# A change to a kernel

A Trainium2 kernel in raw Bass. Each change is traced through the code before it is run; then its result is given, and at the end why.

## The inputs

The reference program's inputs, by name, type and shape:

~~~text
L0_attn_x: float32 [16, 512, 256]
L0_attn_qkv_w: float32 [256, 768]
L0_attn_qkv_b: float32 [768]
L0_attn_rq_w: float32 [256, 64]
L0_attn_rq_b: float32 [64]
L0_attn_rkv_w: float32 [256, 128]
L0_attn_rkv_b: float32 [128]
L0_attn_rout_w: float32 [64, 256]
L0_attn_rout_b: float32 [256]
L0_attn_out_w: float32 [256, 256]
L0_attn_out_b: float32 [256]
L0_attn_gl_w: float32 [16, 1]
L0_attn_gr_w: float32 [16, 1]
L0_ffn_w_up: float32 [1024, 256]
L0_ffn_w_down: float32 [256, 1024]
~~~

## The kernel

This version passes the check below. Parts that the changes do not touch are left out, as marked.

~~~python
from contextlib import ExitStack
import numpy as np
import concourse.bass as bass
from concourse import mybir
ALU = mybir.AluOpType
ACT = mybir.ActivationFunctionType
F32 = mybir.dt.float32
BF16 = mybir.dt.bfloat16
F16 = mybir.dt.float16
X = mybir.AxisListType.X
RADD = bass.bass_isa.ReduceOp.add
P = 128
NEG = -1.0e30
EPS = 1e-5
B, S, D = 16, 512, 256
H, HD = 16, 16
LH, LHD, LAT = 4, 16, 64
LD = LH * LHD
F = 1024
NB = S // P
KT = D // P
FT = F // P
CHUNK = S // LAT
SCALE = float(HD) ** -0.5
LSCALE = float(LHD) ** -0.5
VW = HD + 2
RW = D + H
PVW = 32
# ... lines 29 to 34 stand in the diff
GT = 32
NG = P // GT
BAND = GT + P
HG = H // 4
NU = HG * NB
NPT = 3
MH = 3
NM = -(-NB * H // MH)
# ... lines 43 to 86 left out
WORK_ALL = order_of_work()
WORK_A = [x for x in WORK_ALL if x[0] in "AT"]
WORK_LAST = [x for x in WORK_ALL if x[0] in "OF"]
# ... lines 90 to 106 left out
        self.i, self.par, self.half = i, par, half
        self.known = isinstance(i, int)
        self.first = self.known and i == 0
# ... lines 110 to 117 left out
def count(s, per, k):
    return s.i * per + (k + 1)
def work_use(s, phase, k):
    if phase in "AT" and s.first:
        at = WORK_A.index((phase, k))
        return at % 2, at // 2
    at = (WORK_LAST if s.last and phase in "OF" else WORK_ALL).index((phase, k))
    slot = at % 2
    before = len(WORK_A[slot::2])
    if phase in "AT":
        before -= WORK_PER[slot]
    return slot, s.i * WORK_PER[slot] + (before + at // 2)
# ... lines 130 to 135 stand in the diff
    for i in range(B):
        body(Seq(i, i % 2, i // 2))
def build(nc, x, qkv_w, qkv_b, rq_w, rq_b, rkv_w, rkv_b, rout_w, rout_b, out_w, out_b, gl_w, gr_w,
          w_up, w_down, out):
    with ExitStack() as ctx:
        def sb(name, shape, dt=F32):
            return ctx.enter_context(nc.sbuf_tensor(name, shape, dt))
        def sem(name):
            return ctx.enter_context(nc.semaphore(name))
# ... lines 145 to 153 left out
        wqk = sb("wqk", [P, KT, 2 * D])
# ... lines 155 to 160 left out
        bqk = sb("bqk", [P, 4])
# ... lines 162 to 164 left out
        bv = sb("bv", [P, H, VW])
        brem = sb("brem", [P, RW])
        bout = sb("bout", [P, D])
        glb = sb("glb", [P, HD])
        grb = sb("grb", [P, HD])
        wup_t = sb("wup_t", [P, KT, F], F16)
        wdn_t = sb("wdn_t", [P, FT, D], F16)
        alpha = sb("alpha", [P, 8])
        xtok = sb("xtok", [P, NB, D])
        xres = sb("xres", [P, NB, D])
        xT = sb("xT", [P, KT, S])
# ... lines 176 to 182 stand in the diff
        lat_bd = sb("lat_bd", [P, LH, LAT])
        rv_bd = sb("rv_bd", [P, 2, 2 * LHD])
        lat_oT = sb("lat_oT", [P, S // 2])
        lat_st = sb("lat_st", [P, 3, NB, LH])
        rem = sb("rem", [P, 2, NB, RW])
        nmax = sb("nmax", [P, NB, H])
        nmaxT = sb("nmaxT", [H, 2, S], BF16)
        Pt = sb("Pt", [P, NPT, 4, 2 * P])
        oT = sb("oT", [P, S])
        o_tok = sb("o_tok", [P, NB, H, VW])
        gate = sb("gate", [P, 5, NB, H])
        ytok = sb("ytok", [P, NB, D])
        stats = sb("stats", [P, NB, 6])
        mv = sb("mv", [P, NB, 2])
        rs = sb("rs", [P, 5, NB])
        x1 = sb("x1", [P, NB, D])
# ... lines 199 to 205 stand in the diff
        xn = mixT[:, :, :].rearrange("p t n -> p (t n)").rearrange("p (b d) -> p b d", b=NB)
        lat_p = Pt[:, 0, :, :].rearrange("p b (h l) -> p b h l", h=LH)
        qk_rest = Pt[:, 1, :, :].rearrange("p a b -> p (a b)").rearrange("p (t n) -> p t n", t=2)
        lat_pT = Pt[:, 2, :, :].rearrange("p b (t n) -> p b t n", t=2)
        h_sum = oT
# ... lines 211 to 222 stand in the diff
        tern = sem("tern")
        tern_T = sem("tern_T")
# ... lines 225 to 233 left out
        w_taken = [sem(f"w_taken{k}") for k in range(2)]
# ... lines 235 to 238 left out
        part0 = sem("part0")
        part1 = sem("part1")
        part2 = sem("part2")
        parts_out = sem("parts_out")
        stacks_in = [sem(f"stacks_in{k}") for k in range(2)]
# ... lines 244 to 261 left out
        var2_ready = sem("var2_ready")
        rstd2_ready = sem("rstd2_ready")
# ... lines 264 to 273 stand in the diff
        ssq_mean = sem("ssq_mean")
        hroot = sem("hroot")
# ... lines 276 to 278 left out
        block = ctx.enter_context(nc.Block())
        def p_bank(bank):
# ... lines 281 to 304 stand in the diff
            (brk[LD:2 * LD, :], rkv_b[0:LD].rearrange("(p a) -> p a", a=1)),
            (brv[:, :], rows_of_all(rkv_b[LD:2 * LD], LD)),
            (bv[:, :, 0:HD], bass.AP(qkv_b.tensor, qkv_b.offset + 2 * D, [[0, P], [HD, H], [1, HD]])),
            (brem[:, 0:D], rows_of_all(rout_b, D)),
            (bout[:, :], rows_of_all(out_b, D)),
            (glb[:, :], rows_of_all(gl_w, HD)),
# ... lines 311 to 316 stand in the diff
            eng.wait_ge(semaphore, value)
            eng.sem_inc(passed, 1)
        @block.sync
        def _(sp):
# ... lines 321 to 324 left out
            def load_x(s):
                if not s.first:
                    for t in range(KT):
                        bank, k = p_use(s.before(), t)
# ... lines 329 to 359 stand in the diff
                    wait_alone(sp, w_taken[slot], k + 1)
                if not s.first:
                    wait_alone(sp, nmax_in[1 - s.par], (s.half + s.par) * 16)
                sp.dma_start(nmax_dram.rearrange("j h n -> h j n"), nmaxT[:, :, :]).then_inc(nmax_out, 16)
                wait_alone(sp, nmax_out, count(s, 1, 0) * 16)
                sp.dma_start(Qs[s.par][MAXR:MAXR + 2, :, :], nmax_dram).then_inc(nmax_in[s.par], 16)
            def store_before(s):
                wait_alone(sp, y_ready, count(s, NB, -1))
                sp.dma_start(of_seq(outs, s.i - 1), ytok[:, :, :]).then_inc(y_out, 16)
# ... lines 369 to 379 left out
            with nc.allow_non_contiguous_dma(reason="bias columns, a few hundred elements"):
                load_x(Seq(0, 0, 0))
                for dst, src in loads:
                    sp.dma_start(dst, src).then_inc(w_in, 16)
                for dst, src in ff_loads:
                    sp.dma_start(dst, src).then_inc(ff_in, 16)
# ... lines 386 to 391 left out
            sp.wait_ge(y_out, 16 * B)
        @block.gpsimd
        def _(pool):
            links = [0]
            def link(ins):
                links[0] += 1
                ins.then_inc(pool_chain, 1)
                pool.wait_ge(pool_chain, links[0])
# ... lines 400 to 415 left out
            for g in range(NG):
                rows = slice(g * GT, (g + 1) * GT)
# ... lines 418 to 426 left out
            for half in range(2):
                rows = slice(half * LD, half * LD + LD)
                link(pool.affine_select(out=diag_mask[rows, :, :], in_=diag_mask[rows, :, :],
                                        compare_op=ALU.is_ge, fill=0.0, base=0,
                                        pattern=[[-LHD, LH], [0, LAT]], channel_multiplier=1))
                link(pool.affine_select(out=diag_mask[rows, :, :], in_=diag_mask[rows, :, :],
                                        compare_op=ALU.is_ge, fill=0.0, base=LHD - 1,
                                        pattern=[[LHD, LH], [0, LAT]], channel_multiplier=-1))
            link(pool.memset(dead[0:1, 0, :], 1.0))
# ... lines 436 to 448 stand in the diff
            exclude_k(0)
            exclude_q(0)
            pool.sem_inc(q_consts, 1)
            def p_step(s, k):
                if QK <= k < QK + 4:
# ... lines 454 to 460 stand in the diff
                pt = Pt[:, u % NPT, :, :]
# ... lines 462 to 470 left out
            def f_step(s, k):
# ... lines 472 to 481 left out
                if UP <= k < END:
                    t = k - UP
                    pool.wait_ge(h_hi_ready, count(s, FT, t))
                    if t >= NR:
                        pool.wait_ge(down_done, count(s, FT, t - NR))
# ... lines 487 to 504 left out
            def add_bias(s, b):
                if b == 0:
                    pool.wait_ge(xres_in, count(s, 1, 0) * 16)
                pool.tensor_tensor(xres[:, b, :], xres[:, b, :], bout[:, :], ALU.add).then_inc(xres_done, 1)
# ... lines 509 to 511 left out
            def body(s):
                for u in range(NU):
# ... lines 514 to 521 stand in the diff
                        f_step(s, k)
                    elif later.exists:
# ... lines 524 to 532 left out
        def _(act):
            def p_step(s, k):
                if k == X_T:
                    for t in range(KT):
                        bank, n = p_use(s, t)
                        act.wait_ge(p_full[bank], n + 1)
                        if not s.first:
# ... lines 540 to 542 left out
                        nc.scalar.activation(xT[:, t, :], p_bank(bank), ACT.Copy).then_inc(p_taken[bank], 1)
                if QK <= k < QK + 4:
                    t = k - QK
# ... lines 546 to 552 stand in the diff
                    t = k - QK - 1
                    bank, n = p_use(s, 2 + t)
                    act.wait_ge(p_taken[bank], n + 1)
                    nc.scalar.activation(parts[:, 1, t, :], qk_rest[:, t % 2, :], ACT.Copy).then_inc(part1, 1)
# ... lines 557 to 562 left out
                if LAT_T <= k < LAT_T + 2:
# ... lines 564 to 566 left out
                    nc.scalar.activation(lat_pT[:, 2 * t:2 * t + 2, :, :].rearrange("p b t n -> p (b t n)"),
                                         p_bank(bank), ACT.Copy).then_inc(p_taken[bank], 1)
# ... lines 569 to 573 left out
            def max_high(s, t):
# ... lines 575 to 578 left out
                nc.scalar.activation(nmaxT[:, 0, 2 * P * t:2 * P * (t + 1)], work[0:H, slot, 0:2 * P],
                                     ACT.Copy).then_inc(nmax_hi, 1)
            def copy_o(s, hg):
                act.wait_ge(pv_done, count(s, NU, NB * hg + NB - 1))
# ... lines 583 to 585 left out
                nc.scalar.activation(oT[:, :], oacc[:, hg % 2, :], ACT.Copy).then_inc(oT_ready, 1)
            def weights(s, u):
# ... lines 588 to 591 left out
                if u == 1 and not s.last:
                    act.wait_ge(part2, count(s.next(), 4, 3))
# ... lines 594 to 598 left out
            def f_step(s, k):
# ... lines 600 to 603 left out
                if k == MIX_T:
                    for t in range(KT):
                        slot, n = work_use(s, "F", t)
                        act.wait_ge(w_full[slot], n + 1)
                        nc.scalar.activation(mixT[:, t, :], work[:, slot, :], ACT.Copy
                                             ).then_inc(w_taken[slot], 1)
# ... lines 610 to 614 left out
                if k == XN_T:
                    for t in range(KT):
                        slot, n = work_use(s, "F", 4 + t)
                        act.wait_ge(w_full[slot], n + 1)
                        nc.scalar.activation(xnT[:, 0, t, :], work[:, slot, :], ACT.Copy).then_inc(xn_hi, 1)
                if UP <= k < END:
                    t = k - UP
                    slot, n = work_use(s, "F", 6 + t)
                    act.wait_ge(w_full[slot], n + 1)
# ... lines 624 to 635 stand in the diff
                    if u < NU:
                        weights(s, u)
# ... lines 638 to 645 left out
                for phase, k in SECOND_HALF:
                    if phase == "F":
                        f_step(s, k)
# ... lines 649 to 654 stand in the diff
                elif phase in ("P0", "P1"):
                    p_step(START[phase], k)
            over_sequences(body)
        @block.vector
        def _(dve):
            links = [0]
            def link(ins):
                links[0] += 1
                ins.then_inc(vec_chain, 1)
# ... lines 664 to 670 stand in the diff
            tmp = ytok[:, 0, :].rearrange("p (h d) -> p h d", h=H)
            gl3 = glb[:, :].unsqueeze(1).to_broadcast([P, H, HD])
            gr3 = grb[:, :].unsqueeze(1).to_broadcast([P, H, HD])
            rem3 = brem[:, 0:D].rearrange("p (h d) -> p h d", h=H)
            wro3 = wro[:, 0:D].rearrange("p (h d) -> p h d", h=H)
            for w3, o in [(wv[:, t, :, 0:HD], wv[:, t, :, HD + 1:VW]) for t in range(KT)] + \
                         [(bv[:, :, 0:HD], bv[:, :, HD + 1:VW])]:
                link(nc.vector.tensor_tensor(tmp, w3, gl3, ALU.mult))
                link(nc.vector.tensor_reduce(o, tmp, X, ALU.add))
            link(nc.vector.tensor_tensor(tmp, rem3, gr3, ALU.mult))
            link(nc.vector.tensor_reduce(brem[:, D:RW], tmp, X, ALU.add))
            link(nc.vector.tensor_tensor(tmp, wro3, gr3, ALU.mult))
            nc.vector.tensor_reduce(wro[:, D:RW], tmp, X, ALU.add).then_inc(prep_done, 1)
            def w_step(j):
                if j == 0:
# ... lines 686 to 691 left out
                    nc.vector.tensor_reduce(alpha[:, 2:4], sums, X, ALU.add).then_inc(alpha_part, 1)
# ... lines 693 to 722 left out
            def p_step(s, k):
# ... lines 724 to 745 left out
                if k == LAT_IN:
# ... lines 747 to 750 left out
                    for i in range(2):
                        rows = slice(i * LD, (i + 1) * LD)
# ... lines 753 to 817 left out
            def f_step(s, k):
# ... lines 819 to 830 left out
                if k == GATE:
# ... lines 832 to 845 left out
                    nc.vector.tensor_scalar(ng, e, -1.0, 1.0, ALU.mult, ALU.add).then_inc(gate_g, 1)
                    sync()
                    for b in range(NB):
                        ins = nc.vector.tensor_tensor(mixed[:, b, :].rearrange("p (h d) -> p h d", h=H),
# ... lines 850 to 858 left out
                if k == OUT:
# ... lines 860 to 862 left out
                    for t in range(2):
                        slot, n = take(2 + t)
                        blocks = slice(2 * t, 2 * t + 2)
                        nc.vector.tensor_tensor(ytok[:, blocks, :].rearrange("p b d -> p (b d)"),
                                                work[:, slot, :],
                                                xres[:, blocks, :].rearrange("p b d -> p (b d)"), ALU.add
                                                ).then_inc(w_taken[slot], 1)
                        dve.wait_ge(w_taken[slot], n + 1)
# ... lines 871 to 878 left out
                    nc.vector.tensor_scalar(rs[:, 3, :], mv[:, :, 1], EPS, None, ALU.add).then_inc(var_ready, 1)
# ... lines 880 to 887 left out
                if k == XN_T:
                    for t in range(KT):
                        slot, n = take(4 + t)
                        dve.wait_ge(xn_hi, count(s, KT, t))
                        nc.vector.tensor_tensor(xnT[:, 1, t, :], work[:, slot, :], xnT[:, 0, t, :], ALU.subtract
                                                ).then_inc(w_taken[slot], 1)
# ... lines 894 to 909 stand in the diff
                                            ).then_inc(w_taken[slot], 1)
                    dve.wait_ge(w_taken[slot], n + 1)
                    dve.sem_inc(ssq_mean, 1)
                    dve.wait_ge(hroot, count(s, 1, 0))
                    done(nc.vector.tensor_scalar(rs[:, 3, :], rs[:, 2, :], 1e-8, None, ALU.add))
                    done(nc.vector.reciprocal(rs[:, 2, :], rs[:, 3, :]))
                    dve.wait_ge(down_done, count(s, FT, FT - 1))
                    for b in range(NB):
                        ins = nc.vector.scalar_tensor_tensor(
                            out=ytok[:, b, :], in0=oacc[:, b // 2, (b % 2) * D:(b % 2 + 1) * D],
# ... lines 920 to 922 left out
            def finish_before(s, u):
# ... lines 924 to 927 left out
                if u == NB:
# ... lines 929 to 933 left out
                    nc.vector.tensor_scalar(rs[:, 3, :], mv[:, :, 1], EPS, None, ALU.add).then_inc(var2_ready, 1)
# ... lines 935 to 970 left out
        def _(pe):
            def w_step(j):
                if j >= 2:
# ... lines 974 to 977 left out
                    for a in range(2):
                        for b in range(2):
                            for c in range(4):
# ... lines 981 to 983 left out
                                mm = nc.tensor.matmul((work, oacc)[a][:, b, c * P:(c + 1) * P], src,
# ... lines 985 to 998 left out
            def product(out, lhs, rhs, n=KT):
                for t in range(n):
                    mm = nc.tensor.matmul(out, lhs(t), rhs(t), start=(t == 0), stop=(t == n - 1))
# ... lines 1002 to 1006 left out
            def p_step(s, k):
                if k == X_T:
                    pe.wait_ge(x_in, count(s, 1, 0) * 16)
                    for t in range(KT):
                        bank = bank_p(s, t)
                        for b in range(NB):
                            mm = nc.tensor.transpose(p_bank(bank)[:, b * P:(b + 1) * P],
                                                     xtok[:, b, t * P:(t + 1) * P], ident[:, :])
                        mm.then_inc(p_full[bank], 1)
                if QK <= k < QK + 4:
                    c = k - QK
                    bank = bank_p(s, 2 + c)
                    for t in range(KT):
                        if c == 0:
                            p_taken_by(s, t)
                        mm = nc.tensor.matmul(p_bank(bank), wqk[:, t, c * P:(c + 1) * P], xT[:, t, :],
                                              start=(t == 0), stop=(t == KT - 1))
                    mm.then_inc(p_full[bank], 1)
                if k == LAT_IN:
                    bank = bank_p(s, R_RQ)
                    for t in range(KT):
                        for i in range(2):
                            mm = nc.tensor.matmul(p_bank(bank)[i * LD:(i + 1) * LD, 0:S // 2], wrq[:, t, :],
# ... lines 1030 to 1038 left out
                    for t in range(KT):
                        for i in range(2):
                            mm = nc.tensor.matmul(p_bank(bank)[i * LAT:(i + 1) * LAT, LAT:LAT + LD],
# ... lines 1042 to 1044 left out
                if k == LAT_SCORES:
# ... lines 1046 to 1048 left out
                    for c in range(2):
                        for i in range(2):
                            rows = slice(i * LD, (i + 1) * LD)
# ... lines 1052 to 1055 left out
                    for i in range(2):
                        for c in range(2):
                            o = p_bank(banks[i])[:, c * LH * LAT:(c + 1) * LH * LAT]
                            mm = nc.tensor.matmul(o.rearrange("p (h l) -> p h l", h=LH), identb[:, :],
                                                  lat_mask[:, 2 * i + c, :].unsqueeze(1).to_broadcast([P, LH, LAT]),
                                                  start=False, stop=(c == 1), skip_group_check=True)
                        mm.then_inc(p_full[banks[i]], 1)
# ... lines 1063 to 1069 left out
                if LAT_T <= k < LAT_T + 2:
                    t = k - LAT_T
                    bank = bank_p(s, R_LT + t)
                    for b in range(2 * t, 2 * t + 2):
                        for c in range(2):
                            q = (b % 2) * 2 + c
                            mm = nc.tensor.transpose(
                                p_bank(bank)[:, q * P:(q + 1) * P],
                                lat_p[:, b, 2 * c:2 * c + 2, :].rearrange("p h l -> p (h l)"), ident[:, :])
                    mm.then_inc(p_full[bank], 1)
                if k == LAT_O:
                    p_taken_by(s, R_LT, R_LT + 1)
                    bank = bank_p(s, R_LO)
                    for i in range(2):
                        for t in range(2):
                            at = i * LD + t * 2 * LHD
                            mm = nc.tensor.matmul(p_bank(bank)[at:at + 2 * LHD, 0:S // 2], rv_bd[:, t, :],
                                                  lat_pT[:, 2 * i:2 * i + 2, t, :], start=True, stop=True)
                    mm.then_inc(p_full[bank], 1)
                if k == REMOTE:
                    p_taken_by(s, R_LO)
                if REMOTE <= k < REMOTE + NB // 2:
                    c = k - REMOTE
                    for i in range(2):
                        rows = slice(i * LD, (i + 1) * LD)
                        bank = bank_p(s, R_REM + c + i * (NB // 2))
                        nc.tensor.matmul(p_bank(bank)[:, 0:RW], lat_oT[rows, c * P:(c + 1) * P], wro[rows, :],
# ... lines 1097 to 1103 stand in the diff
                for i in range(n):
                    b, h = (first + i) // H, (first + i) % H
# ... lines 1106 to 1112 stand in the diff
                    mm = nc.tensor.matmul(o[:, :, 0:NG + 1:NG, :], identb[:, g * GT:(g + 1) * GT],
                                          mask_band[:, :, :].unsqueeze(1).to_broadcast([P, n, 2, GT]),
                                          start=False, stop=True, skip_group_check=True)
                mm.then_inc(w_full[slot], 1)
            def maxima_T(s, t):
                slot, k = work_use(s, "A", T_AFTER[t])
                pe.wait_ge(w_taken[slot], k + 1)
                slot = work_bank(s, "T", t)
                for b in range(2):
                    mm = nc.tensor.transpose(work[0:H, slot, b * P:(b + 1) * P], nmax[:, 2 * t + b, :],
                                             ident[:, :])
                mm.then_inc(w_full[slot], 1)
            def scores_T(s, u):
                q, kk = Qs[s.par], Ks[s.par]
                hg, j = u // NB, u % NB
# ... lines 1128 to 1130 left out
                        pe.wait_ge(p_taken[bank], count(s.next(), P_PER[bank], P_PER[bank] - 1))
                if not (isinstance(k, int) and k == 0):
# ... lines 1133 to 1141 stand in the diff
                if j == 0 and hg < 2 and not s.first:
                    pe.wait_ge(y2_ready, count(s, 1, -1))
                if j == 0 and hg >= 2:
                    pe.wait_ge(oT_ready, count(s, HG, hg - 2))
                pe.wait_ge(masked, count(s, NU, v))
                w = 2 * P if j < NB - 1 else P
                for c in range(4):
                    h = 4 * hg + c
                    mm = nc.tensor.matmul(oacc[c * PVW:(c + 1) * PVW, hg % 2, j * P:j * P + w],
                                          Vp[:, s.par, j, h * VW:h * VW + PVW],
                                          Pt[:, v % NPT, c, 0:w], start=(j == 0), stop=(j == NB - 1),
                                          skip_group_check=True)
                mm.then_inc(pv_done, 1)
            def transpose_o(s, hg):
                pe.wait_ge(oT_ready, count(s, HG, hg))
                slot = work_bank(s, "O", hg)
                for b in range(NB):
                    mm = nc.tensor.transpose(work[:, slot, b * P:(b + 1) * P], oT[:, b * P:(b + 1) * P],
                                             ident[:, :])
                mm.then_inc(w_full[slot], 1)
            def down(s, f):
                pe.wait_ge(h_lo_ready, count(s, FT, f))
                for b in range(NB):
                    for j in range(2):
                        mm = nc.tensor.matmul(oacc[:, b // 2, (b % 2) * D:(b % 2 + 1) * D],
# ... lines 1167 to 1170 left out
                mm.then_inc(down_done, 1)
            def f_step(s, k):
                if k == GATE:
                    transpose_o(s, HG - 1)
                if k == MIX_T:
                    slots = [work_bank(s, "F", t) for t in range(KT)]
                    for b in range(NB):
                        pe.wait_ge(mixed_ready, count(s, NB, b))
                        for t in range(KT):
                            mm = nc.tensor.transpose(work[:, slots[t], b * P:(b + 1) * P],
                                                     mixed[:, b, t * P:(t + 1) * P], ident[:, :])
                            if b == NB - 1:
                                mm.then_inc(w_full[slots[t]], 1)
                if k == OUT:
                    for t in range(KT):
                        slot, n = work_use(s, "F", t)
                        pe.wait_ge(w_taken[slot], n + 1)
                    for c in range(2):
                        slot = work_bank(s, "F", 2 + c)
                        for b in range(2 * c, 2 * c + 2):
                            mm = product(work[:, slot, (b % 2) * D:(b % 2 + 1) * D],
                                         lambda t: mixT[:, t, b * P:(b + 1) * P], lambda t: wout[:, t, :])
                        mm.then_inc(w_full[slot], 1)
                if k == XN_T:
                    slots = [work_bank(s, "F", 4 + t) for t in range(KT)]
                    for b in range(NB):
                        pe.wait_ge(xn_ready, count(s, NB, b))
                        for t in range(KT):
                            mm = nc.tensor.transpose(work[:, slots[t], b * P:(b + 1) * P],
                                                     xn[:, b, t * P:(t + 1) * P], ident[:, :])
                            if b == NB - 1:
                                mm.then_inc(w_full[slots[t]], 1)
                if k == UP:
                    pe.wait_ge(oT_ready, count(s, HG, HG - 1))
                if UP <= k < END:
                    f = k - UP
                    slot = work_bank(s, "F", 6 + f)
                    for part in range(2):
                        for t in range(KT):
                            if f == 0 and part == 0:
                                pe.wait_ge(xn_hi, count(s, KT, t))
                            if f == 0 and part == 1:
                                low_slot, n = work_use(s, "F", 4 + t)
                                pe.wait_ge(w_taken[low_slot], n + 1)
                            mm = nc.tensor.matmul(work[:, slot, :], wup_t[:, t, f * P:(f + 1) * P],
                                                  xnT[:, part, t, :], start=(part == 0 and t == 0),
                                                  stop=(part == 1 and t == KT - 1))
                    mm.then_inc(w_full[slot], 1)
                    if f >= TRAIL:
                        down(s, f - TRAIL)
# ... lines 1221 to 1227 stand in the diff
                                                      ones_col[:, :], start=True, stop=True)
                            mm.then_inc(w_full[slot], 1)
                        down(s, f)
            def body(s):
                pe.wait_ge(nmax_in[s.par], (s.half + 1) * 16)
# ... lines 1233 to 1251 left out
                for phase, k in SECOND_HALF:
                    if phase == "F":
# ... lines 1254 to 1256 left out
            for phase, k in PROLOGUE:
                if phase == "W":
                    w_step(k)
                elif phase in ("P0", "P1"):
                    if (phase, k) == ("P0", X_T):
# ... lines 1262 to 1267 stand in the diff
                    p_step(START[phase], k)
                else:
# ... lines 1270 to 1284 left out
        args.append(nc.dram_tensor(name, a.shape, mybir.dt.from_np(a.dtype), kind="ExternalInput").ap())
# ... lines 1286 to 1289 left out
~~~

## The check

Each version is built for the chip and then run in the instruction-level simulator with its race detector on. The run must end, and the outputs must be finite and agree with the reference within bounds. A version can fail by a data race, a semaphore race, a deadlock, NaN or inf, wrong values, a read of memory that it has not written, or a refusal by the build. The simulator fills memory that was never written with NaN and refuses most reads of bytes that still belong to an earlier tile. The race detector takes semaphore waits and drains, with what follows from them, as order. Queue order serves between TensorE's matmuls and transposes, except in the row-tile case below; on another engine it does not order a compute instruction's write after an earlier compute instruction's read, whatever the distance. It also counts as data races, when nothing orders them, two engines on one PSUM bank and 32-partition quadrant, reads included; two matmuls from different row tiles of one tiling mode into one bank and quadrant; and two Pool instructions in which different Q7 cores both read or both write the same 16 partitions, the cores being counted from each operand's start partition. A wait on an engine's compute instruction covers its earlier compute instructions. Most reads of SBUF or PSUM bytes last written under another tensor's name are refused, padding included.

## Change 1, to the kernel above

~~~diff
--- before.py
+++ after.py
@@ -29,6 +29,7 @@
 QPART = (0, 0, 0, 1, 1, 2)
 KPART = (0, 1, 2, 0, 1, 0)
 ROWS = HD * len(QPART)
+STACKED = 16 * 2 * len(QPART)
 EXC, PAD = ROWS, ROWS + 1
 MAXR = ROWS + 2
 KA, KB = ROWS + 2, ROWS + 4
@@ -130,6 +131,8 @@
 def p_use(s, result):
     at = (P_ORDER_FIRST if s.known and s.i < 2 else P_ORDER).index(result)
     return at % 4, s.i * P_PER[at % 4] + at // 4
+def place_of(h):
+    return h % (H // 2) * 2 + h // (H // 2)
 def score_use(s, u):
     return u % 2, s.i * (NU // 2) + u // 2
 def over_sequences(body):
@@ -176,7 +179,7 @@
         pooled = sb("pooled", [P, KT, LAT])
         parts = sb("parts", [P, 3, 4, S], BF16)
         Qs = [sb(f"Qs{k}", [P, H, S], BF16) for k in range(2)]
-        Ks = [sb(f"Ks{k}", [P, H, P + S], BF16) for k in range(2)]
+        Ks = [sb(f"Ks{k}", [P, P + H * S], BF16) for k in range(2)]
         Vp = sb("Vp", [P, 2, NB, H * VW + PVW - VW])
         rqT = sb("rqT", [P, S // 2])
         rk_sb = sb("rk_sb", [P, LAT])
@@ -199,7 +202,7 @@
         mixT = sb("mixT", [P, KT, S])
         xnT = sb("xnT", [P, 2, KT, S], F16)
         hbuf = sb("hbuf", [P, 2, S])
-        hsq = sb("hsq", [P, 2, S])
+        tern_up = sb("tern_up", [P, 2, S])
         h_hi = sb("h_hi", [P, NR, S], F16)
         h_lo = sb("h_lo", [P, NR, S], F16)
         mixed = x1
@@ -211,12 +214,13 @@
         work = ctx.enter_context(nc.psum_tensor("work", [P, 2, 512], F32))
         scores = ctx.enter_context(nc.psum_tensor("scores", [P, 2, 2, 512], F32))
         oacc = ctx.enter_context(nc.psum_tensor("oacc", [P, 2, 512], F32))
-        parts_dram = nc.dram_tensor("parts_scratch", [3, 2 * D, S], BF16, kind="Internal").ap()
+        parts_dram = nc.dram_tensor("parts_scratch", [3, 2, P, 2 * S], BF16, kind="Internal").ap()
         nmax_dram = nc.dram_tensor("nmax_scratch", [2, H, S], BF16, kind="Internal").ap()
         passed = sem("passed")
         w_in = sem("w_in")
         ff_in = sem("ff_in")
         ones_set = sem("ones_set")
+        wqk_ready = sem("wqk_ready")
         consts = sem("consts")
         alpha_part = sem("alpha_part")
         alpha_all = sem("alpha_all")
@@ -264,10 +268,10 @@
         x1_ready = sem("x1_ready")
         xn_ready = sem("xn_ready")
         xn_hi = sem("xn_hi")
+        h_act = sem("h_act")
         h_sq = sem("h_sq")
         h_hi_ready = sem("h_hi_ready")
         h_lo_ready = sem("h_lo_ready")
-        h_added = sem("h_added")
         down_done = sem("down_done")
         y2_ready = sem("y2_ready")
         y2_vec = sem("y2_vec")
@@ -281,24 +285,27 @@
             return scores[:, bank // 2, bank % 2, :]
         nat_all = Qs[1][:, :, :].rearrange("p h n -> p (h n)").bitcast(F32)
         nat = nat_all[:, 0:FT * D], nat_all[:, FT * D:FT * D + KT * F]
-        ternary = [t[:, :, :].rearrange("p k n -> p (k n)").bitcast(BF16) for t in (hbuf, hsq)]
+        ternary = [t[:, :, :].rearrange("p k n -> p (k n)").bitcast(BF16) for t in (hbuf, tern_up)]
         below = Vp[:, 1, :, :].rearrange("p b n -> p (b n)").bitcast(BF16)[:, 0:FT * D]
+        wqk_raw = xres[:, :, :].rearrange("p b d -> p (b d)").rearrange("p (t n) -> p t n", t=KT)
         def in_pairs(stack):
-            return stack[:, :, :].bitcast(F32)
+            flat = stack[:, :, :].rearrange("p h n -> p (h n)") if len(stack.shape) == 3 else stack[:, :]
+            return flat.bitcast(F32)
+        def in_blocks(rows):
+            return rows.rearrange("p (b c) -> p b c", c=P)
         ONE_PAIR = float(np.array([0x3F803F80], np.uint32).view(np.float32)[0])
         def rows_of_all(v, n):
             return bass.AP(v.tensor, v.offset, [[0, P], [1, n]])
         loads = [
             (nat[0].rearrange("p (t d) -> p t d", t=FT), w_up.rearrange("(t p) d -> p t d", p=P)),
             (nat[1].rearrange("p (t f) -> p t f", t=KT), w_down.rearrange("(t p) f -> p t f", p=P)),
-            (wqk[:, :, :], qkv_w[:, 0:2 * D].rearrange("(t p) n -> p t n", p=P)),
+            (wqk_raw, qkv_w[:, 0:2 * D].rearrange("(t p) n -> p t n", p=P)),
             (wrq[:, :, :], rq_w.rearrange("(t p) n -> p t n", p=P)),
             (wrk[:, :, :], rkv_w[:, 0:LD].rearrange("(t p) n -> p t n", p=P)),
             (wrv[:, :, :], rkv_w[:, LD:2 * LD].rearrange("(t p) n -> p t n", p=P)),
             (wout[:, :, :], out_w.rearrange("(t p) n -> p t n", p=P)),
             (wro[0:LD, 0:D], rout_w),
             (wro[LD:2 * LD, 0:D], rout_w),
-            (bqk[:, :], qkv_b[0:2 * D].rearrange("(t p) -> p t", p=P)),
             (brq[0:LD, :], rq_b.rearrange("(p a) -> p a", a=1)),
             (brq[LD:2 * LD, :], rq_b.rearrange("(p a) -> p a", a=1)),
             (brk[0:LD, :], rkv_b[0:LD].rearrange("(p a) -> p a", a=1)),
@@ -311,6 +318,8 @@
             (grb[:, :], rows_of_all(gr_w, HD)),
         ] + [(wv[:, t, :, 0:HD], qkv_w[t * P:(t + 1) * P, 2 * D:3 * D].rearrange("p (h d) -> p h d", h=H))
              for t in range(KT)]
+        loads += [(bqk[h:P:H // 2, :], qkv_b[0:2 * D].rearrange("(t h d) -> h d t", t=4, d=HD)[h])
+                  for h in range(H // 2)]
         ff_loads, loads = loads[:2], loads[2:]
         W_ALL, W_FF = 16 * len(loads), 16 * len(ff_loads)
         def wait_alone(eng, semaphore, value):
@@ -329,31 +338,32 @@
                         wait_alone(sp, p_full[bank], k + 1)
                 sp.dma_start(xtok[:, :, :], of_seq(xs, s.i)).then_inc(x_in, 16)
             def load_xres(s):
-                if not s.first:
+                if s.first:
+                    wait_alone(sp, wqk_ready, KT)
+                else:
                     for t in range(2):
                         slot, k = work_use(s.before(), "F", 2 + t)
                         wait_alone(sp, w_taken[slot], k + 1)
                 sp.dma_start(xres[:, :, :], of_seq(xs, s.i)).then_inc(xres_in, 16)
             def restack(s):
                 if not s.first:
-                    wait_alone(sp, stacks_in[1 - s.par], (s.half + s.par) * (16 * 2 * len(QPART)))
-                for j in range(3):
-                    wait_alone(sp, (part0, part1, part2)[j], count(s, 4, 3))
-                    sp.dma_start(parts_dram[j].rearrange("(t p) n -> p t n", p=P), parts[:, j, :, :]
-                                 ).then_inc(parts_out, 16)
+                    wait_alone(sp, stacks_in[1 - s.par], (s.half + s.par) * STACKED)
                 if s.known and s.i < 2:
                     wait_alone(sp, q_consts, s.i + 1)
                 else:
                     wait_alone(sp, pv_done, count(s, NU, -NU - 1))
-                wait_alone(sp, parts_out, count(s, 1, 0) * 48)
-                for r in range(len(QPART)):
-                    rows = slice(HD * r, HD * r + HD)
-                    sp.dma_start(Qs[s.par][rows, :, :],
-                                 parts_dram[QPART[r], 0:D].rearrange("(h d) n -> d h n", d=HD)
-                                 ).then_inc(stacks_in[s.par], 16)
-                    sp.dma_start(Ks[s.par][rows, :, P:P + S],
-                                 parts_dram[KPART[r], D:2 * D].rearrange("(h d) n -> d h n", d=HD)
-                                 ).then_inc(stacks_in[s.par], 16)
+                for k in range(2):
+                    for j in range(3):
+                        wait_alone(sp, (part0, part1, part2)[j], count(s, 4, 2 * k + 1))
+                        sp.dma_start(parts_dram[j, k], parts[:, j, 2 * k:2 * k + 2, :].rearrange("p t n -> p (t n)")
+                                     ).then_inc(parts_out, 16)
+                    wait_alone(sp, parts_out, count(s, 2, k) * 48)
+                    for r in range(len(QPART)):
+                        rows = slice(HD * r, HD * r + HD)
+                        stack = Qs[s.par][rows, :, :].rearrange("p h n -> p (h n)") if k == 0 else \
+                            Ks[s.par][rows, P:P + H * S]
+                        sp.dma_start(stack, parts_dram[(QPART, KPART)[k][r], k].rearrange(
+                            "(d h) n -> d (h n)", d=HD)).then_inc(stacks_in[s.par], 16)
             def move_max(s):
                 for t in range(2):
                     slot, k = work_use(s, "T", t)
@@ -436,13 +446,14 @@
             pool.memset(live[0:CHUNK, 0, :], 0.0).then_inc(consts, 1)
             def exclude_k(k):
                 link(pool.memset(in_pairs(Ks[k])[EXC:PAD + 1], 0.0))
-                link(pool.memset(Ks[k][EXC:PAD + 1, :, 0:P], NEG))
-                link(pool.memset(Ks[k][EXC:EXC + 1, :, 0:P], 0.0))
-                link(pool.memset(Ks[k][EXC:EXC + 1, :, :].rearrange("p h (b c) -> p h b c", c=P)[:, :, :, 0:1],
-                                 NEG))
-                link(pool.memset(Ks[k][EXC:EXC + 1, :, 1:2], -NEG))
+                link(pool.memset(in_blocks(Ks[k][EXC:PAD + 1, :])[:, 0:NB * H + 1:NB, :], NEG))
+                link(pool.memset(in_blocks(Ks[k][EXC:EXC + 1, :])[:, 0:NB * H + 1:NB, :], 0.0))
+                link(pool.memset(in_blocks(Ks[k][EXC:EXC + 1, :])[:, :, 0:1], NEG))
+                link(pool.memset(in_blocks(Ks[k][EXC:EXC + 1, :])[:, 0:NB * H + 1:NB, P // 2:P // 2 + 1], -NEG))
             def exclude_q(k):
-                link(pool.memset(in_pairs(Qs[k])[EXC:EXC + 1], 0.0))
+                link(pool.memset(in_pairs(Qs[k])[EXC:PAD + 1], 0.0))
+                link(pool.memset(Qs[k][EXC:PAD + 1, :, 0:P], 1.0))
+                link(pool.memset(Qs[k][EXC:EXC + 1, :, 0:P], 0.0))
                 link(pool.memset(Qs[k][EXC:EXC + 1, :, :].rearrange("p h (b c) -> p h b c", c=P)[:, :, :, 0:1],
                                  1.0))
             pool.wait_ge(ones_set, 1)
@@ -454,7 +465,7 @@
                     t = k - QK
                     pool.wait_ge(part1, count(s, 4, t))
                     if t == 0 and not s.first:
-                        pool.wait_ge(parts_out, count(s, 1, -1) * 48)
+                        pool.wait_ge(parts_out, count(s, 2, -1) * 48)
                     pool.tensor_tensor(parts[:, 2, t, :], qk_rest[:, t % 2, :], parts[:, 1, t, :],
                                        ALU.subtract).then_inc(part2, 1)
             def mask(s, u):
@@ -514,8 +525,8 @@
                     mask(s, u)
                     if u == STAT_AT + NB and not s.first:
                         finish_before(s)
-                    if u % NB == NB - 1:
-                        add_bias(s, u // NB)
+                for b in range(NB):
+                    add_bias(s, b)
                 later = s.second_next()
                 for phase, k in SECOND_HALF:
                     if phase == "F":
@@ -546,7 +557,7 @@
                     bank, n = p_use(s, 2 + t)
                     act.wait_ge(p_full[bank], n + 1)
                     if t == 0 and not s.first:
-                        act.wait_ge(parts_out, count(s, 1, -1) * 48)
+                        act.wait_ge(parts_out, count(s, 2, -1) * 48)
                     nc.scalar.activation(parts[:, 0, t, :], p_bank(bank), ACT.Identity,
                                          bias=bqk[:, t:t + 1]).then_inc(part0, 1)
                 if QK < k <= QK + 4:
@@ -624,12 +635,14 @@
                     if t >= 2:
                         act.wait_ge(h_lo_ready, count(s, FT, t - 2))
                         act.wait_ge(h_sq, count(s, FT, t - 2))
-                    nc.scalar.activation(hbuf[:, t % 2, :], work[:, slot, :], ACT.Gelu
-                                         ).then_inc(w_taken[slot], 1)
-                    act.wait_ge(w_taken[slot], n + 1)
-                    if t >= 3:
-                        act.wait_ge(h_added, count(s, FT - 1, t - 3))
-                    nc.scalar.activation(h_sum[:, :] if t == 0 else hsq[:, t % 2, :], hbuf[:, t % 2, :],
+                    gelu = nc.scalar.activation(hbuf[:, t % 2, :], work[:, slot, :], ACT.Gelu)
+                    if t == 0:
+                        gelu.then_inc(w_taken[slot], 1)
+                        act.wait_ge(w_taken[slot], n + 1)
+                    else:
+                        gelu.then_inc(h_act, 1)
+                        act.wait_ge(h_act, count(s, FT - 1, t - 1))
+                    nc.scalar.activation(h_sum[:, :] if t == 0 else work[:, slot, :], hbuf[:, t % 2, :],
                                          ACT.Square).then_inc(h_sq, 1)
             def body(s):
                 for u in range(FIRST_HALF):
@@ -649,6 +662,10 @@
                     elif later.exists:
                         p_step(later, k)
             act.wait_ge(w_in, W_ALL)
+            for t in range(KT):
+                nc.scalar.activation(wqk[:, t, :].rearrange("p (c d h) -> p c d h", c=4, d=HD),
+                                     wqk_raw[:, t, :].rearrange("p (c h d) -> p c d h", c=4, d=HD),
+                                     ACT.Copy).then_inc(wqk_ready, 1)
             for phase, k in PROLOGUE:
                 if phase == "T":
                     max_high(Seq(0, 0, 0), k)
@@ -664,7 +681,7 @@
                 dve.wait_ge(vec_chain, links[0])
             nc.vector.memset(in_pairs(Qs[0])[ROWS:P], ONE_PAIR)
             for k in range(2):
-                nc.vector.memset(in_pairs(Ks[k])[0:ROWS, :, 0:P // 2], 0.0)
+                nc.vector.memset(in_pairs(Ks[k])[0:ROWS, 0:P // 2], 0.0)
                 nc.vector.memset(in_pairs(Ks[k])[ROWS:P], ONE_PAIR).then_inc(ones_set, 1)
             dve.wait_ge(w_in, W_ALL)
             dve.wait_ge(consts, 2)
@@ -894,16 +911,20 @@
                 if UP <= k < END:
                     t = k - UP
                     slot, n = work_use(s, "F", 6 + t)
-                    dve.wait_ge(w_taken[slot], n + 1)
+                    if t == 0:
+                        dve.wait_ge(w_taken[slot], n + 1)
+                    else:
+                        dve.wait_ge(h_act, count(s, FT - 1, t - 1))
                     if t >= NR:
                         dve.wait_ge(down_done, count(s, FT, t - NR))
                     nc.vector.tensor_copy(h_hi[:, t % NR, :], hbuf[:, t % 2, :]).then_inc(h_hi_ready, 1)
                     if t > 0:
+                        if t > 1:
+                            prior_slot, m = work_use(s, "F", 6 + t - 1)
+                            dve.wait_ge(w_taken[prior_slot], m + 1)
                         dve.wait_ge(h_sq, count(s, FT, t))
-                        if t > 1:
-                            dve.wait_ge(h_added, count(s, FT - 1, t - 2))
-                        nc.vector.tensor_tensor(h_sum[:, :], h_sum[:, :], hsq[:, t % 2, :], ALU.add
-                                                ).then_inc(h_added, 1)
+                        nc.vector.tensor_tensor(h_sum[:, :], h_sum[:, :], work[:, slot, :], ALU.add
+                                                ).then_inc(w_taken[slot], 1)
                 if k == END:
                     slot, n = take(14)
                     nc.vector.tensor_scalar(rs[:, 3, :], work[:, slot, 0:NB], 1.0 / F, None, ALU.mult
@@ -1097,7 +1118,7 @@
                                          start=True, stop=True).then_inc(p_full[bank], 1)
             def max_scores(s, v):
                 if v == 0:
-                    pe.wait_ge(stacks_in[s.par], (s.half + 1) * (16 * 2 * len(QPART)))
+                    pe.wait_ge(stacks_in[s.par], (s.half + 1) * STACKED)
                 q, kk = Qs[s.par], Ks[s.par]
                 slot = work_bank(s, "A", v)
                 first, n = MH * v, min(MH, NB * H - MH * v)
@@ -1106,7 +1127,7 @@
                     for g in range(NG):
                         at = b * P + g * GT
                         nc.tensor.matmul(work[g * GT:(g + 1) * GT, slot, i * BAND:(i + 1) * BAND],
-                                         q[0:KA, h, at:at + GT], kk[0:KA, h, at:at + BAND],
+                                         q[0:KA, h, at:at + GT], kk[0:KA, h * S + at:h * S + at + BAND],
                                          start=(i == 0), stop=False, skip_group_check=True)
                 for g in range(NG):
                     o = work[g * GT:(g + 1) * GT, slot, 0:n * BAND].rearrange("p (h c w) -> p h c w", h=n, w=GT)
@@ -1133,9 +1154,15 @@
                     pe.wait_ge(s_taken[slot], k)
                 w = 2 * P if j < NB - 1 else P
                 for c in range(4):
-                    mm = nc.tensor.matmul(scores[:, slot, c // 2, (c % 2) * 2 * P:(c % 2) * 2 * P + w],
-                                          kk[0:KB, 4 * hg + c, P + j * P:2 * P + j * P],
-                                          q[0:KB, 4 * hg + c, j * P:j * P + w], start=True, stop=True)
+                    place = place_of(4 * hg + c)
+                    key = P + place * S + j * P
+                    for g in range(NG):
+                        lo, hi = g * GT, min(g * GT + BAND, w)
+                        mm = nc.tensor.matmul(
+                            scores[g * GT:(g + 1) * GT, slot, c // 2,
+                                   (c % 2) * 2 * P + lo:(c % 2) * 2 * P + hi],
+                            kk[0:KB, key + lo:key + lo + GT],
+                            q[0:KB, place, j * P + lo:j * P + hi], start=True, stop=True)
                 mm.then_inc(s_full[slot], 1)
             def weigh(s, v):
                 hg, j = v // NB, v % NB
@@ -1221,7 +1248,8 @@
                 if k == END:
                     for f in range(FT - TRAIL, FT):
                         if f == FT - 1:
-                            pe.wait_ge(h_added, count(s, FT - 1, FT - 2))
+                            last_slot, n = work_use(s, "F", 6 + FT - 1)
+                            pe.wait_ge(w_taken[last_slot], n + 1)
                             slot = work_bank(s, "F", 14)
                             for b in range(NB):
                                 mm = nc.tensor.matmul(work[:, slot, b:b + 1], h_sum[:, b * P:(b + 1) * P],
@@ -1262,6 +1290,7 @@
                         pe.wait_ge(consts, 1)
                     if (phase, k) == ("P0", QK):
                         pe.wait_ge(w_in, W_ALL)
+                        pe.wait_ge(wqk_ready, KT)
                         pe.wait_ge(consts, 2)
                     if (phase, k) == ("P0", VALUES):
                         pe.wait_ge(prep_done, 1)
~~~

### Trace

1. The diff, hunk by hunk.
 - `STACKED` = 16·2·6 = 192 names the old product; `place_of` maps a head to a place.
 - `Ks[k]` becomes [P, 128+16·512], flat; `hsq` is renamed `tern_up`.
 - `parts_dram` becomes [3, 2, P, 1024]; `wqk_ready` and `h_act` are added, `h_added` removed.
 - `wqk_raw` views `xres`; the `wqk` load goes there; `bqk` loads in eight strided pieces.
 - `load_xres`, `restack`, `exclude_k` and `exclude_q` change, as do the `parts_out` counts.
 - `add_bias` moves behind the masks.
 - ACT permutes `wqk`; Square writes `work`; the DVE add takes the `work` slot.
 - `max_scores` and `scores_T` index the flat stack; `scores_T` is split over four key groups.

2. Weight permutation. For each t, destination "(c d h)" and source "(c h d)" have c=4, d=16, h=8, so output row p of chunk c is d·8+h'. The bias piece h goes to partitions h, h+8, ..., 16 of them, from t·128+h·16+d, which is the same order. `loads +=` comes before `W_ALL`, so the eight pieces are counted. Dim 0 of the destination steps partitions, the only dim the Trainium skill lets a DMA use for that. The copy has three free dims. This agrees.

3. Who orders `xres` as a staging area? The loads write it under its own name, ACT waits `w_in` for `W_ALL`, and two copies raise `wqk_ready` to 2. The first `load_xres` waits for `KT` = 2 before overwriting, and PE waits for 2 before P0's `QK`. ACT needs nothing from SP beyond the loads already issued, so there is no cycle.

4. `restack`. `parts_dram[j, k]` row d·8+h' has columns t·512+n, so "(d h) n -> d (h n)" gives place h'·2+t. `place_of(9)` = 1·2+1 = 3, and head 9 has t=1, h'=1: place 3. `max_scores` runs over places, and `nmaxT` keeps that order back into rows 98 and 99. `scores_T` uses `place` for both operands, while `Vp` stays in head order.
 Semaphores: sequence 0 waits `parts_out` 48, then 96; sequence 1 waits 144, then 192. ACT and Pool wait count(s,2,-1)·48, which is 96 for sequence 1. Each parity gets 6+6 DMAs of 16, so 192. Part waits for k=0 ask 4i+2 and for k=1 4i+4. Old `parts_dram` readers are covered by `stacks_in` of the other parity, waited first.

5. Does moving the `q_consts`/`pv_done` wait ahead of the DRAM stores make a cycle? The `pv_done` value is (i-1)·NU, all weighing through sequence i-2; those products use stacks already loaded. `q_consts` depends on loads issued earlier. ACT's first part for sequence i waits only for stores of i-1. No printed line makes either wait depend on the delayed stores.

6. Bounds of `Ks`. `max_scores` for h=15, b=3, g=3 starts at 7680+480 = 8160 and ends at 8320, the exact width. Blocks number 65; `0:65:4` yields 0, 4, ..., 64. The stack shrinks from 20480 to 16640 bytes, so no space question arises.

7. With head h's pad now being the last key block of head h-1, can wrong keys enter? Block 4h has `PAD` = NEG, and Q's `PAD` row is 1 only for columns 0:128. Queries of block 0 therefore get -1e30, while block 3 of head h-1 has 0 there and sees its keys. Head 0's pad rows 0:96 are zeroed by DVE. Rows 98 and 99 of K stay ones.

8. The +1e30 at column 64. Query 0 has `EXC` 1 and `PAD` 1, so column 64 of the pad cancels to a finite number, and it lies in the middle of the 160-wide band, which the chunk masks at 0 and 4 leave alone. Query 384 of head h-1 also has `EXC` 1 but `PAD` 0: would it meet +1e30 at key 448? Its band in `max_scores` runs over keys 256..415, so it does not. In `scores_T`, j=3, keys 448..479 are group g=2, with lo=64, so queries begin at 448. The pair is never multiplied, and elsewhere `EXC` of Q is 0. The banding is exactly what keeps this out.

9. The banded output. For w=256 the groups write columns 0:160, 32:192, 64:224, 96:256; for w=128 they end at 128. Key lo+r needs at most queries lo+r+1 to lo+r+128, inside each band. Columns outside now keep older PSUM data. Can that be unwritten or huge? These banks are the `p_bank` banks; `X_T`, `QK` and `LAT_T` write all 512 columns and all partitions, and earlier scores are finite, with -1e30 as their only extreme. The old kernel also computed pairs outside the window, so the mask of Pt, left out, had to remove them. Its lines, the `weights` body and `P_ORDER` are not printed, so this carries some remaining risk. Output starts at 0/32/64/96 with contraction from row 0, so these are column tiles of one row tile, and the Trainium skill (TensorE) gives matmul completion in program order, so the single `s_full` increment suffices.

10. Constants. `exclude_k` zeroes rows 96:98, sets pad blocks, clears `EXC` there, then writes column 0 and column 64; every Pool memset in it is linked. `exclude_q` now also writes `PAD`, beside `EXC` on the same Q7 core. The first call follows `ones_set` 1, which covers DVE's earlier Qs[0] memset. The waits before the second calls are left out, but `EXC` there already had to follow the same writers.

11. Squares in PSUM. For t=0 Gelu increments `w_taken` and Square writes `h_sum`. For t=1 Gelu raises `h_act` to 7i+1, ACT waits for it, then Square writes `work[:, slot, :]` in fp32, legal for ScalarE. DVE waits `h_act`, copies `h_hi`, waits `h_sq` at 8i+2 (also covering the earlier `h_sum` write), and adds with one PSUM input. For t=4 it first waits the prior slot's `w_taken`, its own last add. For t=7 the count is 7i+7, seven per sequence. PE's END waits `w_taken` of F-use 13, that last add, before reading `h_sum`. Each use still increments `w_taken` once, and the next PE use of the bank follows it, so ACT, DVE and PE do not meet in a bank. The removed `h_added` waits protected `hsq`, now gone.

12. Does the later release lock PE? Up f now waits for add f-2, whose DVE predecessor waits down f-2-NR; PE has issued downs through f-1-TRAIL. That needs TRAIL ≤ NR+1. Both constants are left out; nothing printed shows a violation.

13. `add_bias` after all masks still precedes Pool's second half and raises `xres_done` four times; the masks do not wait for `OUT` of this sequence in any printed line.

14. No printed line gives a failure. The riskiest new access is the exponent's read of the full score bank after banded writes; the full-width projection writes and the mask on Pt close it. The second is the release in step 12. The forecast is a pass.

Verdict before the run: it passes the check (chance of passing: 80 in 100).

### Result

The version passed the check. It also gave the right result on a Trainium2 chip.

## Why change 1 passed

A near version produced NaN or inf:

~~~text
NonfiniteError: dt.float32@scores_set+1024:[[2048, 128], [256, 4], [1, 128]]_acted has 4 nonfinite elements, 0.006103515625%
~~~

From that version to this one (the hunks that bear on the fault; 7 others are left out):

~~~diff
--- before.py
+++ after.py
@@ -1151,7 +1157,11 @@
                     place = place_of(4 * hg + c)
                     key = P + place * S + j * P
-                    mm = nc.tensor.matmul(scores[:, slot, c // 2, (c % 2) * 2 * P:(c % 2) * 2 * P + w],
-                                          kk[0:KB, key:key + P],
-                                          q[0:KB, place, j * P:j * P + w], start=True, stop=True)
+                    for g in range(NG):
+                        lo, hi = g * GT, min(g * GT + BAND, w)
+                        mm = nc.tensor.matmul(
+                            scores[g * GT:(g + 1) * GT, slot, c // 2,
+                                   (c % 2) * 2 * P + lo:(c % 2) * 2 * P + hi],
+                            kk[0:KB, key + lo:key + lo + GT],
+                            q[0:KB, place, j * P + lo:j * P + hi], start=True, stop=True)
                 mm.then_inc(s_full[slot], 1)
             def weigh(s, v):
~~~

The easiest break was the shared pad. In the old stack each head had its own pad columns, and `scores_T` began at `P + j * P`, so it never read them. Now the pad of one place is block 3 of the place before.

`exclude_k` puts `-NEG`, +1e30, in row `EXC` at column `P // 2` of that block, which is key 448. `exclude_q` leaves row `EXC` of Q at 1 for query 384 and row `PAD` at 0 there, so nothing cancels the +1e30.

The near version multiplies the whole block: `kk[0:KB, key:key + P]` against `q[0:KB, place, j * P:j * P + w]`, so at j = 3 key 448 meets query 384. Its message fits. Offset 1024 is slot 1, where every j = 3 unit falls, since u is then odd. The pattern is 4 heads by 128 queries on 128 partitions, 65536 elements, and 4 nonfinite ones (0.0061%) are one per head. The activation line is left out; an exponential overflowing is likely.

The passing code prevents it with `lo, hi = g * GT, min(g * GT + BAND, w)`: keys 448 to 479 are group 2, whose queries start at 448. The rule comes from the code's constants, the nonfinite check from the message.

The trace in hindsight. Step 8 decided it: it found key 448 against query 384 and said the banding keeps that pair out, which the near run confirms.

Step 8 is false in "elsewhere `EXC` of Q is 0": `exclude_q` writes 1.0 at the first column of every block, so queries 128 and 256 have it too. Neither meets a +1e30 key.

Step 11 is false in "The removed `h_added` waits protected `hsq`": only ACT's did. DVE's and PE's ordered `h_sum`; the `w_taken` waits that the step lists replace them.

Steps 9, 10 and 12 rested on left-out lines: the mask and `weights`, the waits before the second exclusions, and `TRAIL` against `NR`. The passing run settles these doubts for this version, stale score columns included.

To carry over. When separate padding is folded into a neighbour's live data, pair each large constant in the padding with every operand column that can now meet it, and check that the multiplied ranges leave out the pairs where a large positive constant meets a nonzero factor and its cancelling term is zero.
